# A change to a kernel

A Trainium2 kernel in raw Bass. Each change is traced through the code before it is run; then its result is given, and at the end why.

## The inputs

The reference program's inputs, by name, type and shape:

~~~text
x: float32 [6250, 32]
src: int32 [100000]
dst: int32 [100000]
edge_attr3_2x32: float32 [100000, 2, 32]
edge_attr_2: float32 [100000, 2]
edge_attr_3: float32 [100000, 3]
L0_gnn_W1a: float32 [32, 64]
L0_gnn_b1a: float32 [64]
L0_gnn_W2a: float32 [64, 64]
L0_gnn_b2a: float32 [64]
L0_gnn_W1b: float32 [64, 64]
L0_gnn_b1b: float32 [64]
L0_gnn_W2b: float32 [64, 32]
L0_gnn_b2b: float32 [32]
L1_gnn_W1: float32 [32, 32]
L1_gnn_b1: float32 [32]
L1_gnn_W2s: float32 [32, 64]
L1_gnn_b2s: float32 [64]
L1_gnn_W2d: float32 [32, 64]
L1_gnn_b2d: float32 [64]
L1_gnn_attn: float32 [1, 2, 32]
L2_gnn_weight: float32 [4, 4, 32, 32]
L3_gnn_stn1_w: float32 [125, 1, 64]
L3_gnn_stn1_b: float32 [64]
L3_gnn_stn2_w: float32 [125, 64, 64]
L3_gnn_stn2_b: float32 [64]
L3_gnn_stn3_w: float32 [64, 64]
L3_gnn_stn3_b: float32 [64]
L3_gnn_stn4_w: float32 [64, 3]
L3_gnn_stn4_b: float32 [3]
L3_gnn_conv_w: float32 [125, 32, 32]
L3_gnn_conv_b: float32 [32]
~~~

## The kernel

This version passes the check below. Parts that the changes do not touch are left out, as marked.

~~~python
from contextlib import ExitStack, contextmanager
import concourse.bass as bass
import concourse.mybir as mybir
import numpy as np
F32 = mybir.dt.float32
BF16 = mybir.dt.bfloat16
I32 = mybir.dt.int32
ALU = mybir.AluOpType
ACT = mybir.ActivationFunctionType
AX = mybir.AxisListType
N, E = 6250, 100000
D_IN, D_HID, HEADS = 32, 64, 2
K3 = 125
P = 128
NE = 784
PARTS = ((0, 80, 782), (80, 48, 780))
LEAST = 780
LO = 128
NB = -(-N // LO)
KEYS = NB + 1
NN = NB * LO
LAST = N - (NB - 1) * LO
T = 8
G = 104
QUADS = G // 4
# ... lines 26 to 29 left out
SLO, DLO, UV, UVW, SRC, DST, DPOS, HEAD = 0, 1, 2, 4, 7, 8, 9, 10
S_W = HEAD + D_HID
D_W = S_W + 3 * D_IN // 2
# ... lines 33 to 36 left out
class Phase:
# ... lines 38 to 43 left out
    def sems(self, *names):
        return [self.sem(n) for n in names]
@contextmanager
def phase(nc):
    ph = Phase(nc)
    with ExitStack() as ctx:
        ph.ctx = ctx
# ... lines 51 to 56 left out
    def after(self, ins):
        ins.then_inc(self.sem, 1)
        self.n += 1
        self.eng.wait_ge(self.sem, self.n)
# ... lines 61 to 63 left out
class Landings:
    HALF = T // 2
    def __init__(self, ph, name, buffers):
        self.of = [ph.sems(f"{name}{b}a", f"{name}{b}b") for b in range(buffers)]
        self.seen = ph.sem("paced")
# ... lines 69 to 79 left out
class Spare:
    WIDTH = 192
    def __init__(self, k, ph):
        self.of = sb(k, ph, "spare", [LO, T, self.WIDTH])
        self.cleared, self.seen = ph.sems("cleared", "spared")
# ... lines 85 to 93 left out
def sb(k, ph, name, shape, dt=F32):
    ctx = ph.ctx if ph is not None else k.ctx
    return ctx.enter_context(k.nc.sbuf_tensor(f"{name}_{k.nc.next_id()}", shape, dt))
def pb(k, ph, name, shape, dt=F32):
    return ph.ctx.enter_context(k.nc.psum_tensor(f"{name}_{k.nc.next_id()}", shape, dt))
# ... lines 99 to 118 left out
def mid(ap, n):
    return ap.unsqueeze(1).broadcast_to([ap.shape[0], n, ap.shape[1]])
# ... lines 121 to 124 left out
def last(ap, n):
    return ap.unsqueeze(len(ap.shape)).broadcast_to([*ap.shape, n])
def tiles(g):
    return bass.ds(g * T, T)
def load_blocks(k, eng, table, g):
    eng.reg_load(k.registers[eng.engine], table[0:1, bass.ds(g * T + LEAD, T)])
def block_of(k, eng, t):
# ... lines 132 to 139 stand in the diff
    k.column_less = sb(k, None, "column_less", [LO, 8])
    k.lane = sb(k, None, "lane", [LO, 1])
    k.ident = sb(k, None, "ident", [LO, LO])
# ... lines 143 to 146 left out
    k.w = {n: sb(k, None, n, [a.shape[0], int(np.prod(a.shape[1:]))]) for n, a in weights.items()}
    with phase(nc) as ph:
# ... lines 149 to 152 left out
        made, own, cleared, loaded = ph.sems("made", "own", "cleared", "loaded")
        with nc.Block() as block:
            @block.gpsimd
            def _(pool):
                nc.gpsimd.iota(col_i[:], pattern=[[1, LO]], base=0, channel_multiplier=0).then_inc(made, 1)
                nc.gpsimd.iota(lane_i[:], pattern=[[1, 1]], base=0, channel_multiplier=1).then_inc(made, 1)
                nc.gpsimd.iota(diff_i[:], pattern=[[1, LO]], base=0, channel_multiplier=-1).then_inc(made, 1)
# ... lines 160 to 189 left out
class TableWeights:
# ... lines 191 to 200 left out
    def load(self, eng, sem):
        stn2_w, conv_w, tent_w = self.of
        for n in range(2):
            to = self.raw_wide[n * D_HID:(n + 1) * D_HID, :]
            eng.dma_start(to.rearrange("p (k o) -> p k o", k=K3), stn2_w.rearrange("k i o -> i k o")).then_inc(sem, 16)
        for n in range(3):
# ... lines 207 to 209 left out
            eng.dma_start(rows[:, self.SLIM:self.SLIM + self.TENT].rearrange("p (k o) -> p k o", k=16),
                          tent_w.rearrange("a b i o -> i (a b) o")).then_inc(sem, 16)
# ... lines 212 to 216 left out
    STEPS = 4
# ... lines 218 to 232 left out
class Sorter:
    def __init__(self, k):
        self.key = sb(k, None, "key", [P, NE + T, 2])
        self.key_i = sb(k, None, "key_i", [P, NE, 2], I32)
        self.head = sb(k, None, "head", [P, NE, 7])
# ... lines 238 to 247 stand in the diff
    parts = rows.rearrange("(n p t) f -> n p (t f)", p=LO, t=FILL)[bass.ds(n, count)].rearrange("n p f -> p n f")
    of = tile[:].rearrange("p t f -> p (t f)")
    eng.dma_start(parts, mid(of, count)).then_inc(sem, 16)
def load_phase(k, s, src, dst, uv, uvw, s_rows):
    nc = k.nc
    with phase(nc) as ph:
        raw = [sb(k, ph, "raw", [P, NE], I32) for _ in range(2)]
        half = sb(k, ph, "half", [P, 4, NE], I32)
# ... lines 256 to 259 left out
        loaded, own, drawn, filled, hot, counted, cleared, weighed = ph.sems(
            "loaded", "own", "drawn", "filled", "hot", "counted", "cleared", "weighed")
        pairs = NE // T // 2
        with nc.Block() as block:
            @block.sync
            def _(sp):
                sp.wait_ge(cleared, 1)
                for n, of in enumerate((src, dst)):
                    edge_loads(sp, raw[n], of, 1, loaded)
                for to, of, width in ((uv_s, uv, 2), (uvw_s, uvw, 3)):
                    edge_loads(sp, to[:].rearrange("p t f -> p (t f)"), of.rearrange("e f -> (e f)"), width, loaded)
                sp.wait_ge(loaded, 128)
                k.table_w.load(sp, weighed)
                sp.wait_ge(weighed, 16 * TableWeights.LOADS)
            @block.scalar
            def _(act):
                act.wait_ge(drawn, 1)
                for n in range(FILLS):
                    fill_rows(act, s_rows, empty, filled, n)
                act.wait_ge(loaded, 128)
                nc.scalar.copy(s.head[:, :, UV:UVW], uv_s[:])
                nc.scalar.copy(s.head[:, :, UVW:SRC], uvw_s[:])
                act.wait_ge(filled, 16 * FILLS)
            @block.vector
            def _(dve):
# ... lines 285 to 291 left out
                dve.memset(empty[:].bitcast(I32)[:, :, DPOS:DPOS + 1], FAR).then_inc(drawn, 1)
# ... lines 293 to 303 left out
                with dve.Fori(0, pairs) as i:
                    for b in range(2):
                        dve.wait_ge(counted, i * 2 + b)
                        s.one_hots(k, dve, i * 2 + b, b).then_inc(hot, 1)
# ... lines 308 to 310 left out
            def _(pe):
                nc.tensor.matmul(count_p[:], k.zero16[:], zeros(k), start=True, stop=False).then_inc(counted, 1)
                with pe.Fori(0, pairs) as i:
                    for b in range(2):
                        pe.wait_ge(hot, i * 2 + b + 1)
                        for t in range(T):
                            m = nc.tensor.matmul(count_p[:, 0:2 * KEYS], k.ones16[:], s.one[b][:, t, :],
                                                 start=False, stop=False)
                        m.then_inc(counted, 1)
                nc.tensor.matmul(count_p[:], k.zero16[:], zeros(k), start=False, stop=True).then_inc(counted, 1)
def starts_phase(k, s, lists):
    nc = k.nc
    rows = G
    with phase(nc) as ph:
# ... lines 325 to 330 left out
        numbered, own, ready, stored, loaded, cleared = ph.sems(
            "numbered", "own", "ready", "stored", "loaded", "cleared")
        with nc.Block() as block:
            @block.gpsimd
            def _(pool):
                nc.gpsimd.iota(tile_i[:], pattern=[[1, T]], base=0, channel_multiplier=T).then_inc(numbered, 1)
            @block.vector
            def _(dve):
# ... lines 339 to 346 left out
                for n in range(2):
                    at = slice(n * KEYS, (n + 1) * KEYS)
# ... lines 349 to 363 left out
            def _(sp):
                sp.wait_ge(ready, 1)
                for n in range(2):
                    sp.dma_start(lists[n].rearrange("(p t) -> p t", t=T), found_i[:, n, :]).then_inc(stored, 16)
                sp.wait_ge(stored, 32)
                sp.wait_ge(cleared, 2)
                for n, to in enumerate((k.of_src, k.of_dst)):
                    sp.dma_start(to[:, LEAD:LEAD + G * T], lists[n].unsqueeze(0)).then_inc(loaded, 16)
                sp.wait_ge(loaded, 32)
def place_phase(k, s, carried, s_rows, d_rows):
    nc = k.nc
    pairs = NE // T // 2
# ... lines 376 to 382 stand in the diff
        row_now = [sb(k, ph, "row_now", [P, T, S_W]) for _ in range(2)]
        empty = sb(k, ph, "empty", [LO, FILL, D_W])
        before16 = sb(k, ph, "before16", [LO, LO], BF16)
        k.table_w.parts(k, ph)
        hot, ranked, own, placed, headed, seen, fetched, drawn, filled, split, stored = ph.sems(
            "hot", "ranked", "own", "placed", "headed", "seen", "fetched", "drawn", "filled", "split", "stored")
        brought = ph.sems("brought0", "brought1")
        scattered = Landings(ph, "scattered", 2)
        spare = Spare(k, ph)
        def at(x, b):
            return x[b][0:P, :, 0:4 * 2 * KEYS].rearrange("p c (t h) -> p c t h", t=4)
        with nc.Block() as block:
            @block.vector
            def _(dve):
                c = Chain(dve, own)
# ... lines 398 to 417 stand in the diff
                        c.after(dve.tensor_tensor(low[:], low[:], high[:], ALU.bitwise_or))
                        c.after(dve.tensor_scalar(high[:], slot_i[:], 10, 10, ALU.logical_shift_right, ALU.logical_shift_left))
                        scattered.wait(dve, b, i)
                        c.after(dve.tensor_tensor(pos_i[b][:], low[:], high[:], ALU.bitwise_or))
                        dve.tensor_copy(row_now[b][:].bitcast(I32)[:, :, DPOS:DPOS + 1], pos_i[b][:, :, 1:2]).then_inc(placed, 1)
                    k.table_w.split(dve, c, i).then_inc(split, 1)
            @block.tensor
            def _(pe):
                with pe.Fori(0, pairs) as i:
                    for b in range(2):
                        g = i * 2 + b
                        pe.wait_ge(hot, g + 1)
                        one = s.one[b]
# ... lines 431 to 440 left out
            def _(act):
                def heads(i, b):
                    scattered.wait(act, b, i)
                    at8 = bass.ds((i * 2 + b) * T, T)
                    nc.scalar.copy(row_now[b][:, :, 0:7], s.head[:, at8, :]).then_inc(headed, 1)
                    nc.scalar.copy(row_now[b][:].bitcast(I32)[:, :, SRC:DST + 1], s.key_i[:, at8, :]).then_inc(headed, 1)
# ... lines 447 to 501 left out
class Spline:
    WIDTH = 4 * 3 + 2 * 3 + 2 * 2 + 2
    def __init__(self, k, ph, count=T, room=None):
# ... lines 505 to 511 left out
        self.pair = part(18, 4).rearrange("p (t a b) -> p t a b", a=2, b=2)
# ... lines 513 to 526 left out
    def corners(self, dve, c, weights):
        side, count = self.side, self.count
        c.after(dve.tensor_tensor(self.pair[:], last(side[:, :, :, 1], 2),
                                  side[:, :, :, 2].unsqueeze(2).broadcast_to([LO, count, 2, 2]), ALU.mult))
        c.after(dve.tensor_tensor(weights.rearrange("p t (a b) -> p t a b", a=2), last(side[:, :, :, 0], 4),
                                  self.pair[:].rearrange("p t b d -> p t (b d)").unsqueeze(2).broadcast_to([LO, count, 2, 4]), ALU.mult))
    CELL, INDEX, CORNERS = 8, 6, 2
class Tent:
# ... lines 535 to 539 left out
        self.tent = sb(k, ph, "tent", [LO, count, 2, 2])
# ... lines 541 to 556 left out
    def corners(self, dve, c, weights):
        c.after(dve.tensor_tensor(weights.rearrange("p t (a b) -> p t a b", a=2), last(self.tent[:, :, :, 0], 2),
                                  self.tent[:, :, :, 1].unsqueeze(2).broadcast_to([LO, self.count, 2, 2]), ALU.mult))
# ... lines 560 to 569 left out
def turn_phase(k, s_rows, d_rows, h16, sums):
    nc = k.nc
    with phase(nc) as ph:
        row = [sb(k, ph, "row", [LO, T, D_W]) for _ in range(4)]
        hot16 = [sb(k, ph, "hot16", [LO, T, LO], BF16) for _ in range(2)]
        hot_s = [sb(k, ph, "hot_s", [LO, T, LO]) for _ in range(2)]
# ... lines 576 to 582 stand in the diff
        sum_p = [pb(k, ph, f"sum_p{b}", [LO, 2, 512]) for b in range(2)]
        hot, based, own, turned, copied, widened, picked, joined, summed, ready, seen = ph.sems(
            "hot", "based", "own", "turned", "copied", "widened", "picked", "joined", "summed", "ready", "seen")
# ... lines 586 to 590 left out
        with nc.Block() as block:
            @block.sync
            def _(sp):
                with sp.Fori(0, QUADS) as i:
                    for b in range(4):
                        g = i * 4 + b
                        scattered.wait(sp, b, i)
                        sp.sem_inc(ready, 1)
                        sp.wait_ge(based, i * 4 + b)
                        sp.sem_inc(ready, 1)
                        sp.dma_start(row[b][:, :, 0:S_W], group(s_rows, g)).then_inc(loaded[b], 16)
# ... lines 602 to 607 stand in the diff
                dve.sem_inc(based, 3)
                five = k.column[:, 0:5].unsqueeze(1).unsqueeze(1).broadcast_to([LO, T, 3, 5])
                under = k.column_less[:, 0:5].unsqueeze(1).unsqueeze(1).broadcast_to([LO, T, 3, 5])
                with dve.Fori(0, QUADS) as i:
                    c.again()
# ... lines 613 to 619 stand in the diff
                        c.after(dve.tensor_tensor(u1[:], under, whole, ALU.is_equal))
# ... lines 621 to 629 stand in the diff
                        for t in range(T):
                            to = at_block(sums, block_of(k, dve, t))
                            c.after(dve.tensor_tensor(to, to, part(1 - b2, t), ALU.add))
                dve.wait_ge(summed, G + 1)
# ... lines 634 to 638 left out
            def _(pe):
                for n in range(2):
                    m = nc.tensor.matmul(sum_p[1][:, n, :], k.zero16[:], zeros(k), start=True, stop=True)
                m.then_inc(summed, 1)
                with pe.Fori(0, QUADS) as i:
                    for b in range(4):
                        g, b2 = i * 4 + b, b % 2
                        pe.wait_ge(hot, g + 1)
# ... lines 647 to 655 left out
                        m.then_inc(picked, 1)
                        pe.wait_ge(widened, g + 1)
                        pe.wait_ge(based, g + 4)
                        for t in range(T):
                            m = nc.tensor.matmul(part(b2, t), hot_s[b2][:, t, :], basis[b2][:, t, :], start=True, stop=True)
                        m.then_inc(summed, 1)
            @block.scalar
            def _(act):
                with act.Fori(0, QUADS) as i:
                    for b in range(4):
                        g = i * 4 + b
                        act.wait_ge(turned, g + 1)
                        nc.scalar.copy(turned_s[:], turned_p[:]).then_inc(copied, 1)
                        nc.scalar.copy(hot_s[b % 2][:], hot16[b % 2][:]).then_inc(widened, 1)
# ... lines 670 to 674 left out
                        act.wait_ge(picked, g + 1)
                        nc.scalar.copy(row[b][:].bitcast(BF16)[:, :, 2 * S_W:], feat_p[:, :, 0:3 * D_IN]).then_inc(joined, 1)
            @block.gpsimd
            def _(pool):
# ... lines 679 to 693 left out
                for b in range(4):
                    scattered.wait(pool, b, QUADS)
def first_sum_phase(k, d_rows, dest):
    nc = k.nc
    with phase(nc) as ph:
        row = [sb(k, ph, "row", [LO, T, D_W]) for _ in range(4)]
# ... lines 700 to 702 left out
        hot, kept, summed, ready, seen, own = ph.sems("hot", "kept", "summed", "ready", "seen", "own")
        loaded = [ph.sem(f"loaded{b}") for b in range(4)]
        with nc.Block() as block:
            @block.sync
            def _(sp):
                with sp.Fori(0, QUADS) as i:
                    for b in range(4):
                        sp.wait_ge(summed, i * 4 + (b + 1))
                        sp.sem_inc(ready, 1)
                        sp.wait_ge(kept, i * 8 + (2 * b + 2))
                        sp.sem_inc(ready, 1)
                        sp.dma_start(row[b][:], group(d_rows, i * 4 + b)).then_inc(loaded[b], 16)
            @block.vector
            def _(dve):
                with dve.Fori(0, QUADS) as i:
                    for b in range(4):
                        dve.wait_ge(loaded[b], i * 16 + 16)
                        dve.wait_ge(summed, i * 4 + (b + 3))
                        one_hot(k, dve, hot_d[b % 2][:], row[b][:, :, DLO]).then_inc(hot, 1)
                dve.wait_ge(summed, G + 5)
                dve.tensor_copy(dest[:], acc[:, 0:NB, :])
            @block.scalar
            def _(act):
                act.sem_inc(kept, 8)
                with act.Fori(0, QUADS) as i:
                    for b in range(4):
                        act.wait_ge(loaded[b], i * 16 + 16)
                        act.sem_inc(seen, 1)
                        to = tiles(i * 4 + b)
                        nc.scalar.copy(k.lo_d[:, to], row[b][:, :, DLO]).then_inc(kept, 1)
                        nc.scalar.copy(k.src_d[:, to], row[b][:].bitcast(I32)[:, :, SRC]).then_inc(kept, 1)
# ... lines 734 to 755 left out
            def _(sp):
                sp.dma_start(table.rearrange("(j p) f -> p j f", p=LO), src).then_inc(stored, 16)
                sp.wait_ge(stored, 16)
class Layer:
    def __init__(self, weights, biases, C, end=None):
        self.weights, self.biases, self.C, self.end = weights, biases, C, end
    def hold(self, k, ph, K, blocks, onwards):
        self.K, self.blocks, self.onwards, self.ways = K, blocks, onwards, blocks // onwards
        self.weight = sb(k, ph, "weight", [blocks * K, self.ways, onwards * self.C])
# ... lines 765 to 786 left out
def dense_phase(k, src, K, layers, finish, behind=None):
    nc = k.nc
    S = len(layers) - 1
# ... lines 790 to 801 left out
    with phase(nc) as ph:
# ... lines 803 to 811 left out
        turned, back, taken, own, cleared, weighed, ready = ph.sems("turned", "back", "taken", "own", "cleared", "weighed", "ready")
# ... lines 813 to 820 left out
        with nc.Block() as block:
            @block.sync
            def _(sp):
                sp.wait_ge(cleared, S + 1)
                for layer in layers:
                    layer.load(sp, weighed)
            @block.tensor
            def _(pe):
                for step in range(len(chunks) + lags[-1]):
                    for s in range(S + 1, -1, -1):
# ... lines 831 to 835 left out
                        if s == 0:
                            if n >= 2:
                                pe.wait_ge(copied[0], n - 1)
                            for q, blocks in stacks(0, count):
                                of = src[:, first + q:first + q + blocks, :]
                                of = of.rearrange("p j f -> p (j f)") if blocks > 1 else src[:, first + q, :]
                                at = q // packs[0] * LO
# ... lines 843 to 860 left out
                        else:
# ... lines 862 to 866 left out
                            for q, blocks in stacks(S, count):
                                at = q // packs[S] * LO
# ... lines 869 to 960 left out
        to = dest[:, first:first + count, :]
        return dve.tensor_tensor(to, to, made, ALU.add)
    return finish
def dve_phase(k, body):
    nc = k.nc
    with phase(nc) as ph:
        own = ph.sem("own")
        with nc.Block() as block:
            @block.vector
            def _(dve):
                body(dve, Chain(dve, own), ph)
# ... lines 972 to 975 left out
def norm_phase(k, x, dest):
    nc = k.nc
    with phase(nc) as ph:
        mean, var, root = (sb(k, ph, n, [LO, NB]) for n in ("mean", "var", "root"))
        cent, sq = sb(k, ph, "cent", [LO, NB, D_IN]), sb(k, ph, "sq", [LO, NB, D_IN])
        own, ready, rooted = ph.sems("own", "ready", "rooted")
# ... lines 982 to 996 left out
            def _(act):
                act.wait_ge(ready, 1)
                nc.scalar.activation(root[:], var[:], ACT.Sqrt).then_inc(rooted, 1)
def elu_phase(k, v, C, bias=None, degree=None):
# ... lines 1001 to 1003 left out
        own, ready, exped = ph.sems("own", "ready", "exped")
        with nc.Block() as block:
            @block.vector
            def _(dve):
                c = Chain(dve, own)
                mean_and_bias(dve, c, v, C, bias, degree, d)
                dve.tensor_scalar(low[:], v[:], 0.0, None, ALU.min).then_inc(ready, 1)
                dve.wait_ge(exped, 1)
                c.after(dve.tensor_scalar(v[:], v[:], 0.0, -1.0, ALU.max, ALU.add))
                dve.tensor_tensor(v[:], v[:], low[:], ALU.add)
            @block.scalar
            def _(act):
                act.wait_ge(ready, 1)
                nc.scalar.activation(low[:], low[:], ACT.Exp).then_inc(exped, 1)
# ... lines 1018 to 1024 left out
class Table:
    STEPS = 4
    def __init__(self, k, ph, src, K, weights, C, rows, side, wide, piece, table, tail=None, shared=False, banks=5, zs=2):
        self.k, self.src, self.K, self.C, self.rows, self.side = k, src, K, C, rows, side
# ... lines 1029 to 1043 left out
        self.weights = [sb(k, ph, "weights", [LO, rows * side * C], BF16) for _ in weights]
# ... lines 1045 to 1051 left out
        self.taken, self.seen, self.flipped, self.copied, self.made, self.weighed = ph.sems(
            "taken", "seen", "flipped", "copied", "made", "weighed")
# ... lines 1054 to 1059 left out
        for to, of in zip(self.weights, self.weights_of):
# ... lines 1061 to 1065 left out
        return sum(self.counts[q] for q in self.parts_of(h))
    def store(self, sp, g, b, i):
        cells, unit = self.cells, self.unit
        to = self.flat[:, bass.ds(g, 1), :].rearrange("p a (c r u) -> p (a c) r u", c=cells, r=self.rows)
# ... lines 1070 to 1085 left out
        to, rest = self.now[b], self.rest[b][:]
# ... lines 1087 to 1099 left out
        C, side, unit, cells, wide = self.C, self.side, self.unit, self.cells, self.wide * self.C
# ... lines 1101 to 1132 left out
    def multiply(self, pe, g, b, i, parts):
        nc, banks, one, pair = self.k.nc, self.banks, self.side * self.C, 2 * self.parts
# ... lines 1135 to 1137 left out
        for q in parts:
# ... lines 1139 to 1142 left out
            w, at = self.counts[q] * one, self.starts[q] * one
# ... lines 1144 to 1151 left out
def table_phase(k, *args, **kw):
    with phase(k.nc) as ph:
        table = Table(k, ph, *args, **kw)
        own = ph.sem("own")
        shared = 1 in table.takers
        block = lambda g: table.src[:, bass.ds(g, 1), :].rearrange("p a k -> p (a k)")
        with k.nc.Block() as block_:
            @block_.sync
            def _(sp):
                table.sync(sp)
                table.finish(sp)
# ... lines 1163 to 1182 left out
            def _(act):
                table.begin_copies(act)
                with act.Fori(0, NB // 2) as i:
                    for b in range(2):
                        table.scalar(act, i * 2 + b, b, i)
                table.scalar(act, NB - 1, 0, NB // 2, more=False)
            @block_.tensor
            def _(pe):
                table.flip(pe, 0, 0)
                pe.wait_ge(table.weighed, 16 * len(table.weights))
                with pe.Fori(0, NB // 2) as i:
                    for b in range(2):
                        g = i * 2 + b
                        table.flip(pe, g + 1, 1 - b)
                        table.multiply(pe, g, b, i, range(table.parts))
                table.multiply(pe, NB - 1, 0, NB // 2, range(table.parts))
class PairTable:
    PAIRS, PARTS = NB // 2, 25
    STEPS = 2 * PARTS
# ... lines 1202 to 1204 left out
        self.k, self.src, self.K, self.C = k, src, D_HID, C
# ... lines 1206 to 1209 left out
        self.weights = sb(k, ph, "weights", [LO, self.PARTS * self.col])
# ... lines 1211 to 1215 left out
        self.taken, self.seen, self.flipped, self.copied, self.made, self.weighed = ph.sems(
            "taken", "seen", "flipped", "copied", "made", "weighed")
# ... lines 1218 to 1225 left out
    def at(self, q, j, blocks):
        return q * blocks + j
# ... lines 1228 to 1245 left out
    def pair(self, dve, i):
# ... lines 1247 to 1281 left out
        C, cells, unit, rows = self.C, self.cells, self.unit, self.PIECE
# ... lines 1283 to 1303 left out
class Convolution:
    WIDE, SPAN, CELLS = 3, 20, 2
    def __init__(self, k, K, C):
        self.K, self.C = K, C
# ... lines 1308 to 1314 left out
    def __init__(self, k, ph, of, buffers=4):
        self.of, self.ahead = of, buffers - 1
        self.now = [sb(k, ph, "now", [LO, T], I32) for _ in range(buffers)]
        self.ready, self.seen = ph.sem("indexed"), ph.sem("seen")
# ... lines 1319 to 1327 left out
def gather(pool, to, table, indices, i, b, gathered, spare=None):
# ... lines 1329 to 1336 left out
def second_sum_phase(k, table, dest, making):
    nc = k.nc
    with phase(nc) as ph:
        got = [sb(k, ph, "got", [LO, T, 3 * D_HID], BF16) for _ in range(4)]
        hot_d = [sb(k, ph, "hot_d", [LO, T, LO], BF16) for _ in range(2)]
        sum_p = [pb(k, ph, f"sum_p{b}", [LO, T, D_HID]) for b in range(2)]
        hot, summed, own, seen = ph.sems("hot", "summed", "own", "seen")
# ... lines 1344 to 1347 left out
        with nc.Block() as block:
            @block.gpsimd
            def _(pool):
                spare.begin(pool)
                with pool.Fori(0, QUADS) as i:
                    for b in range(4):
                        pool.wait_ge(indices.ready, i * 4 + (b + 1))
                        pool.sem_inc(seen, 1)
                        gather(pool, got, table, indices, i, b, gathered, spare)
            @block.vector
            def _(dve):
# ... lines 1359 to 1362 left out
                def group_of(i, b):
                    g, b2 = i * 4 + b, b % 2
                    one_hot(k, dve, hot_d[b2][:], k.lo_d[:, tiles(g)]).then_inc(hot, 1)
                    dve.wait_ge(summed, g + 1)
# ... lines 1367 to 1382 left out
                dve.wait_ge(summed, G + 1)
# ... lines 1384 to 1387 left out
            def sums(pe, i, b):
                g, b2 = i * 4 + b, b % 2
                pe.wait_ge(hot, g + 1)
# ... lines 1391 to 1395 left out
                m.then_inc(summed, 1)
            @block.sync
            def _(sp):
                other.sync(sp)
            @block.tensor
            def _(pe):
                nc.tensor.matmul(sum_p[1][:].rearrange("p t f -> p (t f)"), k.zero16[:], zeros(k),
                                 start=True, stop=True).then_inc(summed, 1)
                other.flip(pe, 0)
                pe.wait_ge(other.weighed, 16)
# ... lines 1406 to 1417 left out
            def _(act):
                other.scalar(act)
def tent_phase(k, table, t16, dest):
    nc = k.nc
    W = 2 * D_IN + 4
    with phase(nc) as ph:
        got = [sb(k, ph, "got", [LO, T, 2 * W]) for _ in range(4)]
        msg = [sb(k, ph, "msg", [LO, T, D_IN]) for _ in range(2)]
        hot16 = [sb(k, ph, "hot16", [LO, T, LO], BF16) for _ in range(2)]
        hot_s = [sb(k, ph, "hot_s", [LO, T, LO]) for _ in range(2)]
# ... lines 1428 to 1431 left out
        turned_p = pb(k, ph, "turned_p", [LO, T, LO], BF16)
        here_p = pb(k, ph, "here_p", [LO, T, 64])
        acc_p = pb(k, ph, "acc_p", [LO, 4, 512])
        acc = acc_p[:].rearrange("p a (h f) -> p (a h) f", f=D_IN)
        hot, based, turned, copied, widened, picked, summed, own, seen = ph.sems(
            "hot", "based", "turned", "copied", "widened", "picked", "summed", "own", "seen")
# ... lines 1438 to 1444 stand in the diff
            tent.cells(dve, c, head[:, :, UV:UVW], head[:, :, NODE], tent_i[:])
        with nc.Block() as block:
            @block.gpsimd
            def _(pool):
                spare.begin(pool)
                with pool.Fori(0, QUADS) as i:
                    for b in range(4):
                        pool.wait_ge(indices.ready, i * 4 + (b + 1))
                        pool.sem_inc(seen, 1)
                        gather(pool, got, table, indices, i, b, gathered, spare)
# ... lines 1455 to 1462 stand in the diff
                    c.again()
                    for b in range(4):
                        g, b2 = i * 4 + b, b % 2
                        indices.put_part(dve, tent_i, (b + 3) % 4, (b + 3) % 4)
# ... lines 1467 to 1473 stand in the diff
                        for n in range(2):
                            part = v[:, :, n, 0:2 * D_IN].rearrange("p t (d f) -> p t d f", d=2)
                            m = dve.tensor_tensor(part, part, last(tent_w[:, b * T:b * T + T, 2 * n:2 * n + 2], D_IN), ALU.mult)
                        c.after(m)
# ... lines 1478 to 1484 stand in the diff
                        c.after(dve.tensor_tensor(uvw[:], uvw[:], here[:], ALU.subtract))
                        c.after(dve.tensor_scalar(uvw[:], uvw[:], 0.0, 1.0, ALU.max, ALU.min))
                        spline.cell(dve, c, uvw[:])
                        spline.index(dve, c, k.head_s[:, tiles(g), NODE], k.spline_i[:, tiles(g)])
                        spline.corners(dve, c, k.spline_w[:, tiles(g), :])
                dve.wait_ge(summed, G + 2)
                dve.tensor_copy(dest[:], acc[:, 0:NB, :])
            @block.scalar
            def _(act):
                with act.Fori(0, G // 2) as i:
                    for b in range(2):
                        act.wait_ge(turned, i * 2 + (b + 1))
                        nc.scalar.copy(turned_s[:], turned_p[:]).then_inc(copied, 1)
                        nc.scalar.copy(hot_s[b][:], hot16[b][:]).then_inc(widened, 1)
            @block.tensor
            def _(pe):
                clear_sums(k, acc_p, 4).then_inc(summed, 1)
                with pe.Fori(0, QUADS) as i:
                    for b in range(4):
                        g, b2 = i * 4 + b, b % 2
                        pe.wait_ge(hot, g + 1)
# ... lines 1506 to 1514 left out
                        m.then_inc(picked, 1)
                        pe.wait_ge(widened, g + 1)
                        pe.wait_ge(based, g + 1)
                        for t in range(T):
                            m = nc.tensor.matmul(at_block(acc, block_of(k, pe, t)), hot_s[b2][:, t, :], msg[b2][:, t, :],
                                                 start=False, stop=False)
# ... lines 1521 to 1527 stand in the diff
        C, span = self.C, Convolution.SPAN
        return window(g[:], (a * 15 + b * 3 + d) * C, [(span * C, T), (C, n), (1, C)])
    HALVES = 2
    def halves(self, dve, c, at, weights, msg):
        corner, C = self.corner, self.C
        for n in range(4):
            v = corner(at, n // 2, n % 2, 0, 2)
            m = dve.tensor_tensor(v, v, last(weights[:, :, 2 * n:2 * n + 2], C), ALU.mult)
        c.after(m)
        for n in range(4):
            to = corner(at, n // 2, n % 2, 0, 1)
            m = dve.tensor_tensor(to, to, corner(at, n // 2, n % 2, 1, 1), ALU.add)
        c.after(m)
# ... lines 1541 to 1561 stand in the diff
    with phase(nc) as ph:
        got = [sb(k, ph, "got", [LO, T, conv.SPAN * C]) for _ in range(4)]
        msg = [sb(k, ph, "msg", [LO, T, C]) for _ in range(2)]
# ... lines 1565 to 1571 stand in the diff
        with nc.Block() as block:
            @block.gpsimd
            def _(pool):
                spare.begin(pool)
                with pool.Fori(0, QUADS) as i:
                    for b in range(4):
                        pool.wait_ge(indices.ready, i * 4 + (b + 1))
                        pool.sem_inc(seen, 1)
                        gather(pool, got, conv.table, indices, i, b, gathered, spare)
            @block.vector
# ... lines 1582 to 1598 stand in the diff
                with pe.Fori(0, QUADS) as i:
                    for b in range(4):
# ... lines 1601 to 1607 stand in the diff
                        m.then_inc(summed, 1)
                close_sums(k, acc_p, 4).then_inc(summed, 1)
class Splits:
    STEPS = 4
    def __init__(self, k, ph, shape):
        self.rest, self.seen = sb(k, ph, "rest", shape), ph.sem("seen")
# ... lines 1614 to 1621 left out
def score_phase(k, table, feat, d_rows, a):
    nc = k.nc
    H = T * HEADS
    with phase(nc) as ph:
        got = [sb(k, ph, "got", [LO, T, D_HID]) for _ in range(4)]
        prod = [sb(k, ph, "prod", [LO, T, D_HID]) for _ in range(4)]
# ... lines 1628 to 1630 left out
        both, lrelu = sb(k, ph, "both", [LO, T, D_HID]), sb(k, ph, "lrelu", [LO, T, D_HID])
# ... lines 1632 to 1648 left out
        (hot, turned, copied, based, split, e_turned, e_copied, spread, topped, top_picked,
         lessened, exped, exp_split, summed, multiplied, own, seen, fetched, prepared, started, maxed) = (ph.sem(n) for n in names)
# ... lines 1651 to 1661 left out
        with nc.Block() as block:
            @block.sync
            def _(sp):
                with sp.Fori(0, QUADS) as i:
                    for b in range(4):
                        sp.wait_ge(stored[b], i * 32)
                        sp.sem_inc(fetched, 1)
                        sp.dma_start(prod[b][:], group(d_rows, i * 4 + b)[:, :, HEAD:S_W]).then_inc(loaded[b], 16)
            @block.gpsimd
            def _(pool):
                nc.gpsimd.iota(row_i[:], pattern=[[1, 1]], base=0, channel_multiplier=1).then_inc(prepared, 1)
                spare.begin(pool)
                with pool.Fori(0, QUADS) as i:
                    for b in range(4):
                        pool.wait_ge(indices.ready, i * 4 + (b + 1))
                        pool.sem_inc(seen, 1)
                        gather(pool, got, table, indices, i, b, gathered, spare)
            @block.vector
            def _(dve):
                c = Chain(dve, own)
                indices.first(dve)
                for g in range(2):
                    one_hot(k, dve, hot_d[g][:], k.lo_d[:, tiles(g)]).then_inc(hot, 1)
# ... lines 1685 to 1838 left out
def factors_phase(k, lists, a):
    nc = k.nc
    M = G * T
    with phase(nc) as ph:
# ... lines 1843 to 1846 left out
        loaded, own, ready, exped = ph.sems("loaded", "own", "ready", "exped")
# ... lines 1848 to 1853 left out
            def _(sp):
                sp.dma_start(block_i[:], across(lists[1])).then_inc(loaded, 16)
# ... lines 1856 to 1889 left out
            def _(act):
                act.wait_ge(ready, 1)
                nc.scalar.activation(less[:], less[:], ACT.Exp).then_inc(exped, 1)
def message_phase(k, a, dest, conv, shift):
    nc = k.nc
    H, C = T * HEADS, conv.C
    with phase(nc) as ph:
        prod = [sb(k, ph, "prod", [LO, T, D_HID]) for _ in range(4)]
# ... lines 1898 to 1906 left out
        picked, weighed, exped, based_d, summed_d, hot_made, own, fetched, seen = ph.sems(
# ... lines 1908 to 1911 left out
        got = [sb(k, ph, "got", [LO, T, conv.SPAN * C]) for _ in range(2)]
        hot_s = [sb(k, ph, "hot_s", [LO, T, LO]) for _ in range(2)]
# ... lines 1914 to 1916 left out
        hot, based_s, summed_s, asked, stepped = ph.sems("hot", "based_s", "summed_s", "asked", "stepped")
# ... lines 1918 to 1920 left out
        spline, corners = Spline(k, ph, 4 * T, k.src_d[:].bitcast(F32)), Corners(C)
        weight, index = sb(k, ph, "weight", [LO, 4 * T, 8]), sb(k, ph, "index", [LO, 4 * T], I32)
# ... lines 1923 to 1939 left out
            def _(pool):
                with pool.Fori(0, G // 2) as i:
                    for b in range(2):
                        pool.wait_ge(indices.ready, i * 2 + (b + 1))
                        pool.sem_inc(asked, 1)
                        gather(pool, got, conv.table, indices, i, b, gathered)
# ... lines 1946 to 2158 left out
        weights = {
            "attn": across(attn.rearrange("a h f -> (a h f)")), "stn1_b": across(stn1_b), "stn2_b": across(stn2_b),
            "conv_b": across(conv_b),
        }
# ... lines 2163 to 2178 left out
        k.head_s = sb(k, None, "head_s", [LO, (G + 4) * T, 7])
# ... lines 2180 to 2197 left out
        k.spline_w = sb(k, None, "spline_w", [LO, G * T, 8])
# ... lines 2199 to 2207 left out
                def _(sp):
                    full = (NB - 1) * LO
                    sp.dma_start(out[0:full].rearrange("(j p) f -> p j f", p=LO), k.xs[:, 0:NB - 1, :]).then_inc(stored, 16)
                    sp.dma_start(out[full:N], k.xs[0:LAST, NB - 1, :]).then_inc(stored, 16)
                    sp.wait_ge(stored, 32)
# ... lines 2213 to 2232 left out
~~~

## The check

Each version is built for the chip and then run in the instruction-level simulator with its race detector on. The run must end, and the outputs must be finite and agree with the reference within bounds. A version can fail by a data race, a semaphore race, a deadlock, NaN or inf, wrong values, a read of memory that it has not written, or a refusal by the build. The simulator fills memory that was never written with NaN and refuses most reads of bytes that still belong to an earlier tile.

## Change 1, to the kernel above

~~~diff
--- before.py
+++ after.py
@@ -132,8 +132,8 @@
     return eng.snap(k.registers[eng.engine][t], min_val=0, max_val=NB - 1)
 def at_block(ap, v):
     return ap[:, bass.ds(v, 1), :].rearrange("p a f -> p (a f)")
-def one_hot(k, dve, out, lo):
-    return dve.tensor_tensor(out, mid(k.column[:], T), last(lo, LO), ALU.is_equal)
+def one_hot(k, dve, out, lo, column=None):
+    return dve.tensor_tensor(out, mid(k.column[:] if column is None else column, T), last(lo, LO), ALU.is_equal)
 def constants_phase(k, weights, x):
     nc = k.nc
     k.column = sb(k, None, "column", [LO, LO])
@@ -238,10 +238,11 @@
         self.one = [sb(k, None, "one", [P, T, 2 * KEYS], BF16) for _ in range(2)]
         self.run = sb(k, None, "run", [LO, 2 * KEYS])
         k.table_w.hold(k)
-    def one_hots(self, k, dve, g, b):
+    def one_hots(self, k, dve, g, b, column=None):
+        column = k.column[:, 0:KEYS] if column is None else column
         at = self.key[:, bass.ds(g * T, T), :].rearrange("p t a -> p (t a)")
         return dve.tensor_tensor(self.one[b][:].rearrange("p t (a h) -> p (t a) h", a=2),
-                                 mid(k.column[:, 0:KEYS], 2 * T), last(at, KEYS), ALU.is_equal)
+                                 mid(column, 2 * T), last(at, KEYS), ALU.is_equal)
 FILL = 26
 FILLS = SLOTS // (LO * FILL)
 def fill_rows(eng, rows, tile, sem, n, count=1):
@@ -376,7 +377,7 @@
     with phase(nc) as ph:
         rank_p = [pb(k, ph, f"rank_p{b}", [LO, 2, 512]) for b in range(2)]
         total_p = [pb(k, ph, f"total_p{b}", [LO, 512]) for b in range(2)]
-        picked = sb(k, ph, "picked", [P, T, 2 * KEYS])
+        column_p = pb(k, ph, "column_p", [LO, 512])[:, 0:KEYS]
         slot, slot_i = sb(k, ph, "slot", [P, T, 2]), sb(k, ph, "slot_i", [P, T, 2], I32)
         low, high = sb(k, ph, "low", [P, T, 2], I32), sb(k, ph, "high", [P, T, 2], I32)
         pos_i = [sb(k, ph, "pos_i", [P, T, 2], I32) for _ in range(2)]
@@ -398,20 +399,22 @@
                 dve.tensor_scalar(before16[:], k.column[:], k.lane[:], None, ALU.is_gt)
                 c.after(dve.memset(empty[:], 0.0))
                 dve.memset(empty[:, :, SLO:DLO + 1], -1.0).then_inc(drawn, 1)
-                s.one_hots(k, dve, 0, 0).then_inc(hot, 1)
+                c.after(dve.tensor_copy(column_p, k.column[:, 0:KEYS]))
+                s.one_hots(k, dve, 0, 0, column_p).then_inc(hot, 1)
                 with dve.Fori(0, pairs) as i:
                     c.again()
                     for b in range(2):
                         g = i * 2 + b
                         dve.wait_ge(ranked, g)
-                        s.one_hots(k, dve, g + 1, 1 - b).then_inc(hot, 1)
+                        s.one_hots(k, dve, g + 1, 1 - b, column_p).then_inc(hot, 1)
                         dve.wait_ge(ranked, g + 1)
                         c.after(dve.tensor_tensor(
-                            picked[:].rearrange("p (c t) h -> p c t h", c=2), at(rank_p, b),
+                            at(rank_p, b), at(rank_p, b),
                             s.run[0:P, :].unsqueeze(1).unsqueeze(1).broadcast_to([P, 2, 4, 2 * KEYS]), ALU.add))
                         dve.tensor_tensor(s.run[:], s.run[:], total_p[b][:, 0:2 * KEYS], ALU.add)
-                        c.after(dve.tensor_tensor(picked[:], picked[:], s.one[b][:], ALU.mult))
-                        c.after(dve.tensor_reduce(slot[:], picked[:].rearrange("p t (a h) -> p t a h", a=2), AX.X, ALU.add))
+                        c.after(dve.tensor_tensor(at(rank_p, b), at(rank_p, b), s.one[b][:].rearrange("p (c t) h -> p c t h", c=2), ALU.mult))
+                        c.after(dve.tensor_reduce(slot[:].rearrange("p (c t) a -> p c (t a)", c=2),
+                                                  at(rank_p, b).rearrange("p c t (a h) -> p c (t a) h", a=2), AX.X, ALU.add))
                         c.after(dve.tensor_copy(slot_i[:], slot[:]))
                         dve.tensor_scalar(low[:], slot_i[:], LO - 1, 3, ALU.bitwise_and, ALU.logical_shift_left)
                         c.after(dve.tensor_scalar(high[:], slot_i[:], 7, T - 1, ALU.logical_shift_right, ALU.bitwise_and))
@@ -576,7 +579,8 @@
         turned_s = sb(k, ph, "turned_s", [LO, T, LO], BF16)
         basis = [sb(k, ph, "basis", [LO, T, K3 + 1]) for _ in range(2)]
         u, u1 = (sb(k, ph, n, [LO, T, 3, 5]) for n in ("u", "u1"))
-        pair = sb(k, ph, "pair", [LO, T, 25])
+        held_p = pb(k, ph, "held_p", [LO, 512])
+        pair, column_p = held_p[:, 0:T * 25].rearrange("p (t x) -> p t x", t=T), held_p[:, 256:256 + LO]
         sp_ = Spline(k, ph)
         turned_p = pb(k, ph, "turned_p", [LO, T, LO], BF16)
         feat_p = pb(k, ph, "feat_p", [LO, T, LO])
@@ -602,6 +606,7 @@
             @block.vector
             def _(dve):
                 c = Chain(dve, own)
+                dve.tensor_copy(column_p, k.column[:])
                 c.after(dve.memset(sums[:], 0.0))
                 for b in range(2):
                     dve.memset(basis[b][:, :, K3:], 1.0)
@@ -613,7 +618,7 @@
                     for b in range(4):
                         g, b2 = i * 4 + b, b % 2
                         dve.wait_ge(loaded[b], i * 16 + 16)
-                        one_hot(k, dve, hot16[b2][:], row[b][:, :, SLO]).then_inc(hot, 1)
+                        one_hot(k, dve, hot16[b2][:], row[b][:, :, SLO], column_p).then_inc(hot, 1)
                         sp_.cell(dve, c, row[b][:, :, UVW:SRC])
                         whole = last(sp_.whole[:], 5)
                         dve.tensor_tensor(u[:], five, whole, ALU.is_equal)
@@ -621,9 +626,9 @@
                         dve.tensor_tensor(u[:], u[:], last(sp_.side[:, :, 0, :], 5), ALU.mult)
                         c.after(dve.tensor_tensor(u1[:], u1[:], last(sp_.side[:, :, 1, :], 5), ALU.mult))
                         c.after(dve.tensor_tensor(u[:], u[:], u1[:], ALU.add))
-                        c.after(dve.tensor_tensor(pair[:].rearrange("p t (a b) -> p t a b", a=5), last(u[:, :, 0, :], 5),
+                        c.after(dve.tensor_tensor(pair.rearrange("p t (a b) -> p t a b", a=5), last(u[:, :, 0, :], 5),
                                                   u[:, :, 1, :].unsqueeze(2).broadcast_to([LO, T, 5, 5]), ALU.mult))
-                        dve.tensor_tensor(basis[b2][:, :, 0:K3].rearrange("p t (a b) -> p t a b", a=25), last(pair[:], 5),
+                        dve.tensor_tensor(basis[b2][:, :, 0:K3].rearrange("p t (a b) -> p t a b", a=25), last(pair, 5),
                                           u[:, :, 2, :].unsqueeze(2).broadcast_to([LO, T, 25, 5]), ALU.mult).then_inc(based, 1)
                         dve.wait_ge(summed, g + 1)
                         load_blocks(k, dve, k.of_src, g - 1)
@@ -1438,7 +1443,9 @@
         gathered = Landings(ph, "gathered", 4)
         indices = Indices(k, ph, None)
         tent = Tent(k, ph, 4 * T)
-        tent_w, tent_i = sb(k, ph, "tent_w", [LO, 4 * T, 4]), sb(k, ph, "tent_i", [LO, 4 * T], I32)
+        held_p = pb(k, ph, "held_p", [LO, 512])
+        tent_w, column_p = held_p[:, 0:16 * T].rearrange("p (t x) -> p t x", x=4), held_p[:, 256:256 + LO]
+        tent_i = sb(k, ph, "tent_i", [LO, 4 * T], I32)
         spare = Spare(k, ph)
         def cells(dve, c, i):
             head = k.head_s[:, bass.ds(i * (4 * T), 4 * T), :]
@@ -1455,8 +1462,9 @@
             @block.vector
             def _(dve):
                 c = Chain(dve, own)
+                dve.tensor_copy(column_p, k.column[:])
                 cells(dve, c, 0)
-                tent.corners(dve, c, tent_w[:])
+                tent.corners(dve, c, tent_w)
                 for b in range(3):
                     indices.put_part(dve, tent_i, b, b)
                 with dve.Fori(0, QUADS) as i:
@@ -1467,7 +1475,7 @@
                         if b == 0:
                             cells(dve, c, i + 1)
                         dve.wait_ge(summed, g)
-                        one_hot(k, dve, hot16[b2][:], k.head_s[:, tiles(g), SLO]).then_inc(hot, 1)
+                        one_hot(k, dve, hot16[b2][:], k.head_s[:, tiles(g), SLO], column_p).then_inc(hot, 1)
                         gathered.wait(dve, b, i + 1)
                         v = got[b][:].rearrange("p t (c f) -> p t c f", c=2)
                         dve.tensor_copy(there[:], v[:, :, 0, 2 * D_IN:2 * D_IN + 3])
@@ -1478,7 +1486,7 @@
                         c.after(dve.tensor_tensor(v[:, :, 0, 0:2 * D_IN], v[:, :, 0, 0:2 * D_IN], v[:, :, 1, 0:2 * D_IN], ALU.add))
                         dve.tensor_tensor(msg[b2][:], v[:, :, 0, 0:D_IN], v[:, :, 0, D_IN:2 * D_IN], ALU.add).then_inc(based, 1)
                         if b == 3:
-                            tent.corners(dve, c, tent_w[:])
+                            tent.corners(dve, c, tent_w)
                         dve.wait_ge(picked, g + 1)
                         c.after(dve.tensor_tensor(uvw[:], k.head_s[:, tiles(g), UVW:SRC], there[:], ALU.add))
                         c.after(dve.tensor_reduce(here[:], here_p[:, :, 0:9].rearrange("p t (s f) -> p t f s", s=3), AX.X, ALU.add))
@@ -1521,7 +1529,6 @@
                         m.then_inc(summed, 1)
                 close_sums(k, acc_p, 4).then_inc(summed, 1)
 class Corners:
-    STEPS = 3
     def __init__(self, C):
         self.C = C
     def corner(self, g, a, b, d, n):
@@ -1541,21 +1548,12 @@
         for a in range(2):
             m = dve.tensor_tensor(msg[:, a].unsqueeze(2), corner(at, a, 0, 0, 1), corner(at, a, 1, 0, 1), ALU.add)
         return m
-    def sum(self, dve, c, at, weights, msg):
-        corner, C = self.corner, self.C
+    def sum(self, dve, c, at, weights, prod, msg):
         for n in range(4):
-            v = corner(at, n // 2, n % 2, 0, 2)
-            m = dve.tensor_tensor(v, v, last(weights[:, :, 2 * n:2 * n + 2], C), ALU.mult)
+            m = dve.tensor_tensor(prod[:, :, 2 * n:2 * n + 2, :], self.corner(at, n // 2, n % 2, 0, 2),
+                                  last(weights[:, :, 2 * n:2 * n + 2], self.C), ALU.mult)
         c.after(m)
-        for n in range(4):
-            to = corner(at, n // 2, n % 2, 0, 1)
-            m = dve.tensor_tensor(to, to, corner(at, n // 2, n % 2, 1, 1), ALU.add)
-        c.after(m)
-        for a in range(2):
-            to = corner(at, a, 0, 0, 1)
-            m = dve.tensor_tensor(to, to, corner(at, a, 1, 0, 1), ALU.add)
-        c.after(m)
-        return dve.tensor_tensor(msg[:].unsqueeze(2), corner(at, 0, 0, 0, 1), corner(at, 1, 0, 0, 1), ALU.add)
+        return dve.tensor_reduce(msg[:], prod[:].rearrange("p t c f -> p t f c"), AX.X, ALU.add)
 def spline_phase(k, conv, dest):
     nc = k.nc
     C = conv.C
@@ -1565,7 +1563,11 @@
         hot_s = [sb(k, ph, "hot_s", [LO, T, LO]) for _ in range(2)]
         acc_p = pb(k, ph, "acc_p", [LO, 4, 512])
         acc = acc_p[:].rearrange("p a (h f) -> p (a h) f", f=C)
-        hot, based, summed, own, seen = ph.sems("hot", "based", "summed", "own", "seen")
+        prod = sb(k, ph, "prod", [LO, T, 8, C])
+        held_p = pb(k, ph, "held_p", [LO, 512])
+        weight = [held_p[:, 64 * b:64 * b + 64].rearrange("p (t x) -> p t x", x=8) for b in range(2)]
+        column_p = held_p[:, 256:256 + LO]
+        hot, based, weighed, summed, own, seen = ph.sems("hot", "based", "weighed", "summed", "own", "seen")
         gathered = Landings(ph, "gathered", 4)
         indices = Indices(k, ph, k.spline_i)
         spare, corners = Spare(k, ph), Corners(C)
@@ -1582,17 +1584,27 @@
             def _(dve):
                 c = Chain(dve, own)
                 indices.first(dve)
+                c.after(dve.tensor_copy(column_p, k.column[:]))
+                dve.sem_inc(based, 2)
                 with dve.Fori(0, QUADS) as i:
                     c.again()
                     for b in range(4):
                         g, b2 = i * 4 + b, b % 2
                         indices.put(dve, g + 3, (b + 3) % 4)
                         dve.wait_ge(summed, g)
-                        one_hot(k, dve, hot_s[b2][:], k.head_s[:, tiles(g), SLO]).then_inc(hot, 1)
+                        one_hot(k, dve, hot_s[b2][:], k.head_s[:, tiles(g), SLO], column_p).then_inc(hot, 1)
                         gathered.wait(dve, b, i + 1)
-                        corners.sum(dve, c, got[b], k.spline_w[:, tiles(g), :], msg[b2]).then_inc(based, 1)
+                        dve.wait_ge(weighed, g + 1)
+                        corners.sum(dve, c, got[b], weight[b2], prod, msg[b2]).then_inc(based, 1)
                 dve.wait_ge(summed, G + 2)
                 dve.tensor_copy(dest[:], acc[:, 0:NB, :])
+            @block.scalar
+            def _(act):
+                with act.Fori(0, QUADS) as i:
+                    for b in range(4):
+                        g = i * 4 + b
+                        act.wait_ge(based, g + 1)
+                        nc.scalar.copy(weight[b % 2], k.spline_w[:, tiles(g), :]).then_inc(weighed, 1)
             @block.tensor
             def _(pe):
                 clear_sums(k, acc_p, 4).then_inc(summed, 1)
@@ -1601,7 +1613,7 @@
                         g, b2 = i * 4 + b, b % 2
                         load_blocks(k, pe, k.of_src, g)
                         pe.wait_ge(hot, g + 1)
-                        pe.wait_ge(based, g + 1)
+                        pe.wait_ge(based, g + 3)
                         for t in range(T):
                             m = nc.tensor.matmul(at_block(acc, block_of(k, pe, t)), hot_s[b2][:, t, :], msg[b2][:, t, :],
                                                  start=False, stop=False)
~~~

### Trace

**Step 1. The hunks in order.**
- `one_hot` and `Sorter.one_hots` gain an optional `column`.
- place_phase: `picked` (SBUF) goes. `column_p` (one PSUM bank) arrives, and the add, multiply and reduce run in place on `at(rank_p, b)`.
- turn_phase: `held_p` (one bank) holds `pair` in columns 0 to 199 and `column_p` in 256 to 383.
- tent_phase: `held_p` holds `tent_w` in columns 0 to 127 and `column_p` in 256 to 383.
- `Corners`: `STEPS` goes, and `sum` takes `prod` and ends in a reduce.
- spline_phase: `prod` in SBUF. `held_p` holds `weight[0]` (0 to 63), `weight[1]` (64 to 127) and `column_p` (256 to 383). There is a new semaphore `weighed`, a new scalar block, `based` starts at 2, and the PE waits for `g + 3`.

**Step 2. PSUM space.**
- place_phase: `rank_p` is [2, 512] fp32, two banks, twice, so 4; `total_p` 2; `column_p` 1. That is 7 of 8.
- turn_phase: `turned_p` is 8·128·2 = 2048 bytes, 1 bank; `feat_p` 4096 bytes, 2; `sum_p` 2·2 = 4; `held_p` 1. That is exactly 8.
- tent_phase: 1 + 1 + 4 + 1 = 7 in printed lines; lines 1428 to 1431 are left out.
- spline_phase: 4 + 1 = 5.

Nothing printed exceeds 8.

**Step 3. Operand rules for the new PSUM operands.** The Trainium skill's PSUM page allows a VectorE instruction at most one tensor input from PSUM, and asks for 4-byte writes.
- place_phase: rank with `s.run`, and rank with `s.one[b]`; one PSUM input each. In `one_hots`, `column_p` meets `self.key` in SBUF.
- turn_phase: `pair` is written from `u` twice (SBUF), then read with `u`.
- tent_phase: `part` is `got` in SBUF, times `tent_w`.
- spline_phase: `corner(...)` is `got`, times `weight`.

All PSUM outputs are F32, and none of these is on gpsimd. The operands are legal.

**Step 4. place_phase: can the PE overwrite `rank_p[b]` while it is edited in place?** At g = 0 the vector engine waits `ranked` ≥ 1, then edits `rank_p[0]`. The PE's next use of `rank_p[0]` is g = 2, behind `pe.wait_ge(hot, g + 1)`, so `hot` ≥ 3. The third `hot` increment is `s.one_hots(k, dve, g + 1, 1 - b, column_p)` at g = 1. It is issued after the g = 0 reduce, whose `c.after` has waited for completion. At g = 1 the PE works in `rank_p[1]`, a different bank. A middle trip, g = 400, gives the same with `hot` ≥ 403 before bank 0 is rewritten. The order holds on the vector side; the PE's matmul lines 431 to 440 are left out, so their start flags are not visible.

**Step 5. place_phase: shapes and first write.** `at` gives [P, 2, 4, 100], as KEYS = 50. `s.one[b]` as "p (c t) h" is [P, 2, 4, 100]. The reduce view "p c t (a h) -> p c (t a) h" has t step 100 and a step 50, so (t a) merges to 8 of step 50; the output "p c (t a)" is [P, 2, 8] over `slot`. They match. `column_p` is written by `c.after(dve.tensor_copy(column_p, ...))` before the first `one_hots`, and that wait closes it.

**Step 6. turn_phase and tent_phase: who touches `held_p`?** In turn_phase `pair` and `column_p` appear only in the vector block. The scalar block reads `turned_p` and `feat_p`, and the PE writes `sum_p` parts; these have their own banks. `column_p` is written before `c.after(dve.memset(sums[:], 0.0))`, a later instruction of the same in-order engine, and that wait comes before any read.

In tent_phase `tent_w` is written by `tent.corners(dve, ...)` and read by the vector multiply, and `column_p` is vector-only. The refill at `if b == 3` follows the last multiply on the same engine, which `c.after(m)` completed. One engine owns the bank in both phases.

**Step 7. spline_phase: semaphore counts.** `dve.sem_inc(based, 2)` gives 2. ACT waits `based` ≥ g + 1: g = 0 needs 1 and g = 1 needs 2, so both copies start at once. g = 2 needs 3, which is the sum of g = 0. `weight[0]` is thus not rewritten until its reader has finished: the multiply is completed by `c.after(m)` and the increment sits on the reduce. DVE waits `weighed` ≥ g + 1. At g = 50 ACT needs 51, given by the sum of g = 48, which also used `weight[0]`. At g = 103 it needs 104, given by the sum of g = 101. The PE's `g + 3` equals 2 plus g + 1 sums. No cycle appears, and the bytes of each weight are ordered.

**Step 8. spline_phase: is the bank ordered, and not only the bytes?** `held_p` is [LO, 512] fp32, 2048 bytes: one bank. ACT writes it with `nc.scalar.copy(weight[b % 2], ...)`, and DVE reads it with `one_hot(..., column_p)` and the multiply with `weight[b2]`. The PSUM page says two engines on one bank and one quadrant at once collide even at disjoint columns, and that the guard must be by bank.

Trip g = 0: after `based` reaches 2, ACT may copy `weight[0]` then `weight[1]`, all 128 partitions. DVE runs `indices.put`, `wait_ge(summed, 0)`, which holds at once, and then `one_hot`, reading `column_p` over 8·128 = 1024 elements per partition. The wait on `weighed` stands after that `one_hot`, so no wait separates it from ACT's copy.

The multiply at g = 0 waits only for `weighed` ≥ 1; ACT's copy for g = 1 writes the same bank meanwhile and is not ordered with that multiply.

Trip g = 1: the g = 0 reduce raises `based` to 3, and ACT writes `weight[0]` for g = 2. DVE goes on to `one_hot` for g = 1, which waits for `summed` ≥ 1, an increment given by `clear_sums`, not by ACT. Again no edge exists. The same holds for trips up to g = 102; the sum of g = 101 is the last that releases a copy. The question closes as a fault: ACT writes and DVE reads share one bank in all quadrants with no order.

**Step 9. Remaining places.** `prod` is written by four multiplies that cover corners 0 to 7 before the reduce, with `c.after(m)` between. Its reuse at g + 1 is on the same in-order vector queue. `Corners.STEPS` has no printed user; other uses would be in left-out lines. `prod` adds 8·8·C·4 bytes of SBUF, 8 KiB if C = 32; the total cannot be formed.

**Step 10. Weighing.** place_phase, turn_phase and tent_phase hold their banks under one engine or ordered handoffs. In spline_phase the new scalar copies and the vector reads of `column_p` share `held_p` without an edge, and both become ready together at g = 0, so overlap is expected on practically any schedule. The forecast is a PSUM bank conflict reported by the race detector.

Verdict before the run: it fails with a data race (chance of passing: 7 in 100).

### Result

The version failed with a data race.

~~~text
PsumBankConflict: PSUM bank conflict (core 0): DVE READ(held_p_16295) and the earlier Activation WRITE(held_p_16295) both use PSUM bank 4, partitions 0-31, and nothing orders them: the earlier instruction is Activation instruction #7489 and engine DVE is only synchronized with Activation instructions through #7487.
Prior Instruction I-16720 : ACT TensorCopy out=[dt.float32@held_p_16295_set+64:[[512, 128], [1, 64]]] in=[dt.float32@spline_w_13654_set:R[Activation_tmp_16727][[6656, 128], [1, 64]]]  update:S[weighed_16298]++1
Current Instruction I-16577 : DVE TensorTensor out=[dt.float32@hot_s_16291_set:[[1024, 128], [1, 1024]]] in=[dt.float32@held_p_16295_set+256:[[512, 128], [0, 8], [1, 128]], dt.float32@head_s_1047_set:R[DVE_tmp_16584][[6048, 128], [7, 8], [0, 128]]] op=AluOpType.is_equal  update:S[hot_16296]++1
~~~

## Trying a fix

Step 8 found this: Activation's copy to `held_p_16295` at +64, `weight[1]`, is #7489, DVE's `one_hot` reads `column_p` at +256, and DVE is synchronized only through #7487. Each weight buffer and `column_p` needs its own bank, because the existing counts already order each weight buffer.

~~~diff
--- before.py
+++ after.py
@@ -1565,7 +1565,7 @@
         acc = acc_p[:].rearrange("p a (h f) -> p (a h) f", f=C)
         prod = sb(k, ph, "prod", [LO, T, 8, C])
-        held_p = pb(k, ph, "held_p", [LO, 512])
-        weight = [held_p[:, 64 * b:64 * b + 64].rearrange("p (t x) -> p t x", x=8) for b in range(2)]
-        column_p = held_p[:, 256:256 + LO]
+        held_p = pb(k, ph, "held_p", [LO, 3, 512])
+        weight = [held_p[:, b, 0:64].rearrange("p (t x) -> p t x", x=8) for b in range(2)]
+        column_p = held_p[:, 2, 0:LO]
         hot, based, weighed, summed, own, seen = ph.sems("hot", "based", "weighed", "summed", "own", "seen")
         gathered = Landings(ph, "gathered", 4)
~~~

Only DVE touches the column bank. ACT's copy for g + 2 waits for `based` at g + 3, after the reduce of g, and DVE's multiply waits for `weighed` at g + 1, so each weight bank is ordered. PSUM use rises from 5 to 7 of 8 banks. The risk left is a later fault that the first conflict hid, in the new reduce or past this phase, and it looks small. Chance of passing: 90 in 100.

The patched version failed with a data race.

~~~text
RaceCondition: Single-core race (core 0)
WRITE(prod_16294) without proper synchronization with prior op READ(prod_16294) which is DVE instruction #15788, but this WRITE is only synchronized with DVE instructions through #15787.
Prior Instruction I-16601 : DVE TensorReduce wait:S[own_16300]>=1 out=[dt.float32@msg_16289_set:[[256, 128], [1, 256]]] in=[dt.float32@prod_16294_set:[[2048, 128], [256, 8], [1, 32], [32, 8]]] op=AluOpType.add axis=AxisListType.X  update:S[based_16297]++1
Current Instruction I-16628 : DVE TensorTensor wait:S[weighed_16298]>=R[DVE_tmp_16625] out=[dt.float32@prod_16294_set:[[2048, 128], [256, 8], [1, 64]]] in=[dt.float32@got_16286_set:[[5120, 128], [640, 8], [1, 64]], dt.float32@held_p_16295_set+512:[[1536, 128], [8, 8], [1, 2], [0, 32]]] op=AluOpType.mult 
~~~

### A second try, on top of the first

The first fault is gone: the bank conflict no longer shows, and `held_p_16295` is read at +512, `weight[1]`. A race that it hid now shows. I-16628 is the g = 1 multiply in `Corners.sum`, writing `prod_16294`. I-16601, DVE #15788, is the g = 0 `tensor_reduce` that reads it. DVE is synchronized only through #15787, because `c.after(m)` closes the multiplies and nothing on DVE waits for the reduce. The `weighed` wait does not help, since ACT copies `weight[1]` at `based` 2, before that reduce. Step 9's in-order queue does not order this. The change's single `prod` set it off. The reduce already raises `based`: with 2 to start and g sums ended it is g + 2, so DVE must wait for that before the multiplies.

~~~diff
--- before.py
+++ after.py
@@ -1595,4 +1595,5 @@
                         one_hot(k, dve, hot_s[b2][:], k.head_s[:, tiles(g), SLO], column_p).then_inc(hot, 1)
                         gathered.wait(dve, b, i + 1)
+                        dve.wait_ge(based, g + 2)
                         dve.wait_ge(weighed, g + 1)
                         corners.sum(dve, c, got[b], weight[b2], prod, msg[b2]).then_inc(based, 1)
~~~

At g = 0 the wait needs 2, given by `sem_inc`; at g = 1 it needs 3, the completion of the reduce of g = 0; at g = 103 it needs 105. Each count comes from earlier DVE work, so no deadlock arises. The next increment comes after the wait, so it cannot race. No space is added. Another hidden fault in this phase, or likely in left-out lines, is the risk left, and it looks small. Chance of passing: 90 in 100.

The patched version passed the check.

The pass confirms that separate banks and the wait on `based` clear both reports. It was not run on a chip. The wait is a real edge, but DVE may no longer issue the next multiplies while the reduce is unfinished. Two `prod` buffers would also do, for more SBUF. "Nothing on DVE waits for the reduce" is false: `dve.wait_ge(summed, g)`, reached through the PE, covers it, but two groups later. For the second fault the runs show the detector's refusal and not harm on a chip, so the wait on `based` may do no more than satisfy the check there.

## Why change 1 failed

The rule for the first fault is in the message and in the Trainium skill's PSUM page: two engines are ordered per bank and quadrant, not per address. In the passing kernel `one_hot` read SBUF `k.column`, and no scalar block existed in this phase.

The second rule is the detector's: between two DVE compute instructions, a write must be synchronized with an earlier read of the same bytes, and queue order alone does not count. Before the change the products stayed in `got[b]`, and the next group worked in another of the four buffers. The change gave all groups one `prod`.

The skill page says a ScalarE write meeting a VectorE read in one bank and quadrant raises `PSUM_COLLISION`, and colliding reads mostly return wrong data, so a chip would be harmed by the first fault where the accesses overlap (not run).

The trace in hindsight. The forecast was right, by the real cause of the first report: step 8, which asked about the bank after step 7 had closed the bytes.

Step 9 missed the second fault: it took "the same in-order vector queue" as enough for the reuse of `prod` at g + 1, and the second run refused that.

Step 4 is false in "A middle trip, g = 400" and "`hot` ≥ 403": NE // T = 784 // 8 = 98, so g runs from 0 to 97. At g = 48, bank 0 is rewritten behind `hot` ≥ 51. The conclusion is unaffected. Step 1 is loose in saying that the reduce runs in place on `at(rank_p, b)`: it reads that bank and writes `slot` in SBUF, as step 5 has it.

Steps 2 (tent_phase banks) and 4 (PE flags) touch left-out lines and say so. The SBUF total left open in step 9 is settled as far as this: the build placed the program with its one `prod`. The patched version keeps the place, turn and tent changes, so no fault the check can see lies there.

To carry over. When a change packs several small operands into one PSUM bank, list which engines touch each and order every pair of accesses from different engines by bank and quadrant; semaphores that protect only the bytes of one operand do not order its neighbours. When it adds one scratch buffer to a loop, also find the wait between its last read and its next write, on the same engine too.
